# A change to a kernel

A Trainium2 kernel in raw Bass. Each change is traced through the code before it is run; then its result is given, and at the end why.

## The inputs

The reference program's inputs, by name, type and shape:

~~~text
x: float32 [8, 128, 256]
ctx_1024: float32 [8, 128, 128]
L0_xattn_Wq: float32 [256, 2048]
L0_xattn_Wk: float32 [128, 2048]
L0_xattn_Wv: float32 [128, 2048]
L0_xattn_Wo: float32 [2048, 256]
L0_xattn_gq: float32 [128]
L0_xattn_gk: float32 [128]
L0_ffn_gate_W_packed: int32 [2048, 128]
L0_ffn_gate_scales: float32 [2048, 8]
L0_ffn_up_W_packed: int32 [2048, 128]
L0_ffn_up_scales: float32 [2048, 8]
L0_ffn_down_W_packed: int32 [256, 1024]
L0_ffn_down_scales: float32 [256, 64]
~~~

## The kernel

This version passes the check below. Parts that the changes do not touch are left out, as marked.

~~~python
from contextlib import ExitStack
import concourse.bass as bass
from concourse import mybir
from concourse.alu_op_type import AluOpType as ALU
ACT = mybir.ActivationFunctionType
AX_X = mybir.AxisListType.X
F32 = mybir.dt.float32
F16 = mybir.dt.float16
BF16 = mybir.dt.bfloat16
I32 = mybir.dt.int32
U16 = mybir.dt.uint16
P = 128
B, T, DIM = 8, 128, 256
CD = 128
H, D = 16, 128
INNER = H * D
MLP = 2048
BLK = 32
KD = DIM // P
HG = 4
NG = H // HG
NS = B * NG
CH = MLP // (2 * P)
HT = 512
EPS = 1e-5
S_X = 2.0 ** 8
S_W = 2.0 ** 10
S_C = 2.0 ** 7
S_M = 2.0 ** 10
S_Q = 2.0 ** 6
S_K = 2.0 ** 8
S_P = 2.0 ** 10
S_U = 2.0 ** 7
S_F = 2.0 ** 5
S_I = 2.0 ** 3
S_QQ = 2.0 ** 3
FP4_BIAS = 2.0 ** 14
def part(view, n, shape):
    names = "abcd"[:len(shape)]
    sizes = dict(zip(names, shape))
    return view[:, 0:n].rearrange(f"p ({' '.join(names)}) -> p {' '.join(names)}", **sizes)
def need(eng, sem, value):
    if value > 0:
        eng.wait_ge(sem, value)
def xattn_ffn(nc, x, ctx, ctx_t, wq, wk, wv_t, wo, gq, gk, packed, scales, out):
    with ExitStack() as stack:
        def sb(name, shape, dt):
            return stack.enter_context(nc.sbuf_tensor(name, shape, dt))
        def sem(name):
            return stack.enter_context(nc.semaphore(name))
        bank = [stack.enter_context(nc.psum_tensor(f"bank{i}", [P, 512], F32)) for i in range(8)]
        x_sb = sb("x_sb", [P, B, DIM], F32)
        xt_hi = sb("xt_hi", [P, KD, B * T], F16)
        xt_lo = sb("xt_lo", [P, KD, B * T], F16)
        wq_hi = sb("wq_hi", [P, KD, INNER], F16)
        wq_lo = sb("wq_lo", [P, KD, INNER], F16)
        wk_hi = sb("wk_hi", [P, INNER], F16)
        wk_lo = sb("wk_lo", [P, INNER], F16)
        ct_hi = sb("ct_hi", [P, B * T], F16)
        ct_lo = sb("ct_lo", [P, B * T], F16)
        cx_hi = sb("cx_hi", [P, B * CD], F16)
        cx_lo = sb("cx_lo", [P, B * CD], F16)
        m_hi = sb("m_hi", [P, H, DIM], F16)
        m_lo = sb("m_lo", [P, H, DIM], F16)
        ident = sb("ident", [P, P], F32)
        ones = sb("ones", [P, 1], F16)
        ones_b = sb("ones_b", [P, 1], BF16)
        zeros = sb("zeros", [P, P], F16)
        mhalf = sb("mhalf", [P, B], F32)
        gains = sb("gains", [P, 3], F32)
        NF = CH * 3 * DIM
        stage = sb("stage", [P, 2 * NF], F32)
        wq_f = part(stage[:, 0:4096], 4096, (KD, INNER))
        wk_f = stage[:, 4096:6144]
        wv_f = stage[:, 6144:8192]
        wo_f = stage[:, 8192:12288]
        codes = stage[:, 0:NF].bitcast(I32)
        scale_f = stage[:, NF:2 * NF]
        ffn = sb("ffn", [P, 4 * NF], F16)
        wf_hi = ffn[:, 0:2 * NF]
        wf_lo = ffn[:, 2 * NF:4 * NF]
        xn1 = ffn[:, 0:4096].bitcast(F32)
        ct_f = ffn[:, 4096:6144].bitcast(F32)
        cx_f = ffn[:, 6144:8192].bitcast(F32)
        q_ring = sb("q_ring", [P, 2, 2, 512], F16)
        k_ring = sb("k_ring", [P, 2, 2, 512], F16)
        u_ring = sb("u_ring", [P, 2, 2, 512], F16)
        pt_ring = sb("pt_ring", [P, 2, 2, 512], F16)
        q_sq = sb("q_sq", [P, 512], F32)
        q_sq_lo = sb("q_sq_lo", [P, 512], F16)
        k_sq = sb("k_sq", [P, HG, T], F32)
        kn = sb("kn", [P, 2, 512], F32)
        prob = sb("prob", [P, 2, 512], F32)
        pn = sb("pn", [P, 2, 512], F32)
        kms = sb("kms", [P, 4, HG], F32)
        kss = sb("kss", [P, 4, HG], F32)
        k_rstd = sb("k_rstd", [P, 4, HG], F32)
        qms = sb("qms", [P, 4, HG], F32)
        q_rstd = sb("q_rstd", [P, 4, HG], F32)
        neg_top = sb("neg_top", [P, 4, HG], F32)
        den = sb("den", [P, 4, HG], F32)
        rden = sb("rden", [P, 4, HG], F32)
        stats = sb("stats", [P, B, 6], F32)
        mean_var = sb("mean_var", [P, B, 2], F32)
        var_eps = sb("var_eps", [P, B], F32)
        rstd = sb("rstd", [P, B], F32)
        ln2_raw = sb("ln2_raw", [P, 6], F32)
        ln2_small = sb("ln2_small", [P, 4], F32)
        xn2 = sb("xn2", [P, DIM], F32)
        CW = 3 * DIM
        code16 = sb("code16", [P, CW], U16)
        sign16 = sb("sign16", [P, CW], U16)
        sc_hi = sb("sc_hi", [P, CW], BF16)
        sc_lo = sb("sc_lo", [P, CW], F16)
        q_sq_hi = q_sq[:, :].bitcast(BF16).rearrange("p (n two) -> p n two", two=2)[:, :, 1]
        def code_chunk(c):
            return codes[:, c * CW:c * CW + CW].bitcast(U16)
        x_in = [sem(f"x_in{i}") for i in range(2)]
        W_NAMES = ("ct_a", "wk0", "wq0", "wk1", "wq1", "wk2", "wq2", "wk3", "wq3", "cx_a", "ct_b", "cx_b",
                   "wv", "wo0", "wo1")
        w_in = {n: sem(f"{n}_in") for n in W_NAMES}
        gains_in, codes_in, scales_in = sem("gains_in"), sem("codes_in"), sem("scales_in")
        out_done = sem("out_done")
        const_done, gain_done = sem("const_done"), sem("gain_done")
        dve_self = sem("dve_self")
        pool_self = sem("pool_self")
        w_hi = sem("w_hi")
        lo_done = {n: sem(f"{n}_lo_done") for n in W_NAMES[:-3]}
        ln_var, ln_rstd, ln_norm = sem("ln_var"), sem("ln_rstd"), sem("ln_norm")
        ln_turned, ln_hi, ln_lo = sem("ln_turned"), sem("ln_hi"), sem("ln_lo")
        m_prod, m_hi_done, m_lo_done = sem("m_prod"), sem("m_hi_done"), sem("m_lo_done")
        k_proj, k_turned, q_proj, q_sumsq = sem("k_proj"), sem("k_turned"), sem("q_proj"), sem("q_sumsq")
        scores, p_turned, mixed, out_proj = sem("scores"), sem("p_turned"), sem("mixed"), sem("out_proj")
        k_squared, kt_hi, q_squared = sem("k_squared"), sem("kt_hi"), sem("q_squared")
        exps, pt_hi = sem("exps"), sem("pt_hi")
        k_summed, k_meansq, k_normed, kt_lo = sem("k_summed"), sem("k_meansq"), sem("k_normed"), sem("kt_lo")
        q_meansq, q_lo, topped, neg_topped = sem("q_meansq"), sem("q_lo"), sem("topped"), sem("neg_topped")
        q_sq_split = sem("q_sq_split")
        rden_done, pt_lo, u_hi, u_lo = sem("rden_done"), sem("pt_lo"), sem("u_hi"), sem("u_lo")
        residual = sem("residual")
        k_rstd_done, q_rstd_done, p_normed = sem("k_rstd_done"), sem("q_rstd_done"), sem("p_normed")
        coded, signed, joined = sem("coded"), sem("signed"), sem("joined")
        sc_hi_done, sc_lo_done = sem("sc_hi_done"), sem("sc_lo_done")
        hi_decoded, decoded = sem("hi_decoded"), sem("decoded")
        ln2_stats, ln2_mean, ln2_var, ln2_rstd = (sem(f"ln2_{n}") for n in ("stats", "mean", "var", "rstd"))
        ln2_norm, ln2_turned, ln2_hi, ln2_lo = (sem(f"ln2_{n}") for n in ("norm", "turned", "hi", "lo"))
        gate_up, gelued, hidden, h_hi, h_lo = (sem(n) for n in ("gate_up", "gelued", "hidden", "h_hi", "h_lo"))
        down, summed, y_done = sem("down"), sem("summed"), sem("y_done")
        def head_piece(w, g):
            return w[..., 512 * g:512 * g + 512]
        splits = [("ct_a", ct_f[:, 0:2 * T], ct_hi[:, 0:2 * T], ct_lo[:, 0:2 * T], S_C)]
        for g in range(NG):
            splits.append((f"wk{g}", head_piece(wk_f, g), head_piece(wk_hi, g), head_piece(wk_lo, g), S_W))
            splits.append((f"wq{g}", head_piece(wq_f, g), head_piece(wq_hi, g), head_piece(wq_lo, g), S_W))
        splits += [("cx_a", cx_f[:, 0:2 * CD], cx_hi[:, 0:2 * CD], cx_lo[:, 0:2 * CD], S_C),
                   ("ct_b", ct_f[:, 2 * T:], ct_hi[:, 2 * T:], ct_lo[:, 2 * T:], S_C),
                   ("cx_b", cx_f[:, 2 * CD:], cx_hi[:, 2 * CD:], cx_lo[:, 2 * CD:], S_C)]
        order = {piece[0]: n for n, piece in enumerate(splits)}
        GPSIMD_LOWS = ("wq2", "wq3")
        MG = H // 2
        FIRST, LAST = -3, NS + 4
        def valid(t):
            return 0 <= t < NS
        def batch_end(t):
            return 0 <= t < NS - NG and t % NG == NG - 1
        def heads(view):
            return view.rearrange("p (h n) -> p h n", h=HG)
        S_BANK, T_BANK, U_BANK, K_BANK, Q_BANK, O_BANK, R_BANK = (bank[0], bank[1]), *bank[2:8]
        M_BANK = (O_BANK, U_BANK)
        def top(t):
            return R_BANK[:, 8 + HG * (t % 2):8 + HG * (t % 2) + HG]
        LN_PARTS = [(0, 2), (2, 4), (4, 6), (6, 8)]
        def turn_view(s):
            b = S_BANK[(s - 1) % 2] if s < NS else R_BANK
            return b[:, 0:256].rearrange("p (k t) -> p k t", k=KD)
        def ln_view(n):
            if n == 0:
                return U_BANK[:, :].rearrange("p (k t) -> p k t", k=KD), slice(0, 2 * T)
            return turn_view(n + 1), slice(T * (n + 1), T * (n + 2))
        def ln2_view(b):
            return turn_view(NG * b + 10)
        def ln_slot(s):
            return s - 1 if 2 <= s < B else None
        TILES = [(c0 + dc, half, i) for c0 in range(0, CH, 2) for half in range(2) for dc in range(2)
                 for i in range(2)]
        NU = len(TILES)
        GATE, UP = (4, 5), (0, 1)
        SUM = (2, 3, 7, 6)
        def sum_tile(half, t):
            return bank[SUM[2 * half + t // 2]][:, DIM * (t % 2):DIM * (t % 2) + DIM]
        def first_tile(half):
            return next(u for u, x in enumerate(TILES) if x[1] == half)
        def last_tile(half):
            return max(u for u, x in enumerate(TILES) if x[1] == half)
        def slot_part(s):
            for c, base in ((0, 8), (1, 19), (2, 30)):
                if base <= s < base + 6:
                    return c, s - base
            return None
        def slot_weights(s):
            for c, base in ((0, 11), (1, 23)):
                if base <= s < base + 12:
                    return c, (s - base) // 2, (s - base) % 2
            return None
        PART_TILE = {3: 2, 4: 8, 5: 11, 6: 16, 7: 19}
        def tile_parts(u):
            for c, base in PART_TILE.items():
                if base <= u < base + 3:
                    return [(c, 2 * (u - base)), (c, 2 * (u - base) + 1)]
            return []
        block = stack.enter_context(nc.Block())
        @block.sync
        def _(sp):
            x_v = x.rearrange("(b t) n -> t b n", t=T)
            wo_v = wo.rearrange("(h d) n -> d h n", d=D)
            wq_v = wq.rearrange("(k p) n -> p k n", p=P)
            def load(name, dst, src):
                sp.dma_start(dst, src).then_inc(w_in[name], 16)
            def load_wk(g):
                load(f"wk{g}", head_piece(wk_f, g), head_piece(wk, g))
            def load_wq(g):
                load(f"wq{g}", head_piece(wq_f, g), head_piece(wq_v, g))
            def load_wo(i):
                load(f"wo{i}", part(wo_f[:, 2048 * i:2048 * i + 2048], 2048, (8, DIM)),
                     wo_v[:, 8 * i:8 * i + 8, :])
            load("ct_a", ct_f[:, 0:2 * T], ctx_t[:, 0:2 * T])
            load_wk(0)
            load_wq(0)
            load_wk(1)
            load_wq(1)
            load_wk(2)
            load("wv", wv_f, wv_t)
            load_wo(0)
            load_wq(2)
            load_wk(3)
            load_wq(3)
            sp.dma_start(x_sb[:, 2:B, :], x_v[:, 2:B, :]).then_inc(x_in[1], 16)
            cx_v = ctx.rearrange("(b t) c -> t b c", t=T)
            load("cx_a", part(cx_f, 2 * CD, (2, CD)), cx_v[:, 0:2, :])
            load_wo(1)
            load("ct_b", ct_f[:, 2 * T:], ctx_t[:, 2 * T:])
            load("cx_b", part(cx_f[:, 2 * CD:], (B - 2) * CD, (B - 2, CD)), cx_v[:, 2:B, :])
            for g in range(NG):
                sp.wait_ge(lo_done[f"wk{g}"], 1)
                sp.wait_ge(lo_done[f"wq{g}"], 1)
            sp.dma_start(codes, packed).then_inc(codes_in, 16)
            sp.wait_ge(m_prod, MG)
            for i in range(8):
                sp.dma_start(scale_f[16 * i:16 * i + 16, :],
                             scales[i:i + 1, :].broadcast_to([16, NF])).then_inc(scales_in, 16)
            out_v = out.rearrange("(b t) n -> t b n", t=T)
            for b in range(B):
                sp.wait_ge(y_done, b + 1)
                sp.dma_start(out_v[:, b, :], x_sb[:, b, :]).then_inc(out_done, 16)
            sp.wait_ge(out_done, 16 * B)
        @block.gpsimd
        def _(pool):
            nc.gpsimd.memset(ident[:, :], 0.0).then_inc(pool_self, 1)
            nc.gpsimd.memset(mhalf[:, :], -0.5).then_inc(pool_self, 1)
            nc.gpsimd.memset(ones[:, :], 1.0).then_inc(pool_self, 1)
            nc.gpsimd.memset(ones_b[:, :], 1.0).then_inc(pool_self, 1)
            nc.gpsimd.memset(zeros[:, :], 0.0).then_inc(pool_self, 1)
            pool.wait_ge(pool_self, 5)
            nc.gpsimd.affine_select(out=ident[:, :], in_=ident[:, :], compare_op=ALU.not_equal, fill=1.0,
                                    base=0, pattern=[[-1, P]], channel_multiplier=1).then_inc(const_done, 1)
            def ln_root(n):
                pool.wait_ge(ln_var, n + 1)
                a, b = LN_PARTS[n]
                nc.gpsimd.tensor_tensor(rstd[:, a:b], var_eps[:, a:b], mhalf[:, a:b], ALU.pow).then_inc(ln_rstd, 1)
            def ln_norm_tile(t):
                pool.wait_ge(ln_rstd, t // 2 + 1)
                nc.gpsimd.tensor_scalar(xn1[:, DIM * t:DIM * t + DIM], x_sb[:, t, :], mean_var[:, t, 0:1],
                                        rstd[:, t:t + 1], ALU.subtract, ALU.mult).then_inc(ln_norm, 1)
            def low(piece):
                name, src, hi, lo, _ = splits[order[piece]]
                pool.wait_ge(w_hi, order[piece] + 1)
                nc.gpsimd.tensor_tensor(lo, src, hi, ALU.subtract).then_inc(lo_done[name], 1)
            def normalise_weights(t):
                pool.wait_ge(rden_done, t + 1)
                need(pool, p_turned, t - 1)
                nc.gpsimd.tensor_tensor(
                    heads(pn[:, t % 2, :]), heads(prob[:, t % 2, :]),
                    rden[:, t % 4, :].unsqueeze(2).broadcast_to([P, HG, T]), ALU.mult).then_inc(p_normed, 1)
            def square_low(t):
                pool.wait_ge(q_squared, t + 1)
                need(pool, q_sumsq, t)
                nc.gpsimd.tensor_tensor(q_sq_lo[:, :], q_sq[:, :], q_sq_hi, ALU.subtract).then_inc(q_sq_split, 1)
            def key_root(t):
                pool.wait_ge(k_meansq, t + 1)
                nc.gpsimd.tensor_tensor(k_rstd[:, t % 4, :], kms[:, t % 4, :], mhalf[:, 0:HG],
                                        ALU.pow).then_inc(k_rstd_done, 1)
            def query_root(t):
                pool.wait_ge(q_meansq, t + 1)
                nc.gpsimd.tensor_tensor(q_rstd[:, t % 4, :], qms[:, t % 4, :], mhalf[:, 0:HG],
                                        ALU.pow).then_inc(q_rstd_done, 1)
            def ln2_root(b):
                pool.wait_ge(ln2_var, b + 1)
                nc.gpsimd.tensor_tensor(ln2_small[:, 3:4], ln2_small[:, 2:3], mhalf[:, 0:1],
                                        ALU.pow).then_inc(ln2_rstd, 1)
            def ln2_norm_tile(b):
                pool.wait_ge(ln2_rstd, b + 1)
                need(pool, ln2_turned, b)
                nc.gpsimd.tensor_scalar(xn2[:, :], x_sb[:, b, :], ln2_small[:, 0:1], ln2_small[:, 3:4],
                                        ALU.subtract, ALU.mult).then_inc(ln2_norm, 1)
            def weights(c, n, a=0, b=DIM):
                w, sc = ((wf_hi, sc_hi), (wf_lo, sc_lo))[n // 3]
                if n == 0 and a == 0:
                    if c == 0:
                        pool.wait_ge(ln_turned, B - 1)
                    pool.wait_ge(joined, 2 * c + 2)
                    pool.wait_ge(sc_hi_done, c + 1)
                if n == 3 and a == 0:
                    pool.wait_ge(sc_lo_done, c + 1)
                k = slice(DIM * (n % 3) + a, DIM * (n % 3) + b)
                mags = code_chunk(c).bitcast(F16).rearrange("p (two n) -> p two n", two=2)
                dst = w[:, c * 2 * CW:c * 2 * CW + 2 * CW].rearrange("p (two n) -> p two n", two=2)
                ins = nc.gpsimd.tensor_tensor(dst[:, :, k], mags[:, :, k],
                                              sc[:, k].unsqueeze(1).broadcast_to([P, 2, b - a]), ALU.mult)
                if n == 2 and b == DIM:
                    ins.then_inc(hi_decoded, 1)
                if n == 5 and b == DIM:
                    ins.then_inc(decoded, 1)
            ln_root(0)
            for s in range(FIRST, LAST):
                if valid(s - 1):
                    normalise_weights(s - 1)
                if valid(s + 1):
                    square_low(s + 1)
                if valid(s + 3):
# ... lines 330 to 354 left out
        def _(act):
            act.dma_start(x_sb[:, 0:2, :], x.rearrange("(b t) n -> t b n", t=T)[:, 0:2, :]).then_inc(x_in[0], 16)
            act.dma_start(gains[:, 0:1], gq).then_inc(gains_in, 16)
            act.dma_start(gains[:, 1:2], gk).then_inc(gains_in, 16)
            def split(piece):
                name, src, hi, lo, scale = splits[order[piece]]
                act.wait_ge(w_in[name], 16)
                ins = nc.scalar.activation(hi, src, ACT.Copy, scale=scale)
                if name in GPSIMD_LOWS:
                    ins = nc.scalar.activation(src, src, ACT.Copy, scale=scale)
                ins.then_inc(w_hi, 1)
            def ln_high(n):
                act.wait_ge(ln_turned, n + 1)
                src, t = ln_view(n)
                nc.scalar.activation(xt_hi[:, :, t], src, ACT.Copy, scale=S_X).then_inc(ln_hi, 1)
            def m_high(i):
                act.wait_ge(m_prod, i + 1)
                nc.scalar.activation(m_hi[:, 2 * i:2 * i + 2, :],
                                     M_BANK[i % 2][:, :].rearrange("p (h n) -> p h n", h=2),
                                     ACT.Copy, scale=S_M).then_inc(m_hi_done, 1)
            def weights_high(t):
                act.wait_ge(p_turned, t + 1)
                need(act, mixed, t - 1)
                nc.scalar.activation(pt_ring[:, t % 2, 0, :], T_BANK[:, :], ACT.Copy, scale=S_P).then_inc(pt_hi, 1)
            def mix_high(t):
                act.wait_ge(mixed, t + 1)
                need(act, out_proj, t - 1)
                nc.scalar.activation(u_ring[:, t % 2, 0, :], U_BANK[:, :], ACT.Copy,
                                     scale=S_U / (S_C * S_P)).then_inc(u_hi, 1)
            def exponentials(t):
                act.wait_ge(neg_topped, t + 1)
                need(act, p_normed, t - 1)
                for i in range(HG):
                    h = slice(T * i, T * i + T)
                    ins = nc.scalar.activation(prob[:, t % 2, h], S_BANK[t % 2][:, h], ACT.Exp,
                                               scale=q_rstd[:, t % 4, i:i + 1], bias=neg_top[:, t % 4, i:i + 1],
                                               accum_out=den[:, t % 4, i:i + 1])
                ins.then_inc(exps, 1)
            def keys_high(t):
                act.wait_ge(k_turned, t + 1)
                need(act, scores, t - 1)
                nc.scalar.activation(k_ring[:, t % 2, 0, :], T_BANK[:, :], ACT.Copy, scale=S_K).then_inc(kt_hi, 1)
            def square_keys(t):
                act.wait_ge(k_proj, t + 1)
                need(act, k_summed, t)
                nc.scalar.activation(k_sq[:, :, :].rearrange("p h d -> p (h d)"), K_BANK[:, :],
                                     ACT.Square, scale=1.0 / (S_W * S_C)).then_inc(k_squared, 1)
            def queries_high(t):
                act.wait_ge(q_proj, t + 1)
                need(act, scores, t - 1)
                nc.scalar.activation(q_ring[:, t % 2, 0, :], Q_BANK[:, :], ACT.Copy,
                                     scale=gains[:, 2:3])
            def square_queries(t):
                act.wait_ge(q_proj, t + 1)
                need(act, q_sumsq, t)
                nc.scalar.activation(q_sq[:, :], Q_BANK[:, :], ACT.Square,
                                     scale=S_QQ / (S_W * S_X)).then_inc(q_squared, 1)
            def ln2_high(b):
                act.wait_ge(ln2_turned, b + 1)
                nc.scalar.activation(xt_hi[:, :, T * b:T * b + T], ln2_view(b), ACT.Copy,
                                     scale=S_X).then_inc(ln2_hi, 1)
            def scales_high(c):
                if c == 0:
                    act.wait_ge(scales_in, 16 * 8)
                need(act, hi_decoded, c)
                need(act, sc_lo_done, c)
                nc.scalar.activation(sc_hi[:, :], scale_f[:, c * CW:c * CW + CW], ACT.Copy,
                                     scale=S_F * FP4_BIAS).then_inc(sc_hi_done, 1)
            def gelu(u):
                act.wait_ge(gate_up, u + 1)
                if u < 2:
                    act.wait_ge(p_normed, NS - 1 + u)
                else:
                    act.wait_ge(hidden, u - 1)
                nc.scalar.activation(prob[:, u % 2, :], bank[GATE[u % 2]][:, :], ACT.Gelu_apprx_tanh,
                                     scale=1.0 / (S_F * S_X)).then_inc(gelued, 1)
            def hidden_high(u):
                act.wait_ge(hidden, u + 1)
                if u < 2:
                    act.wait_ge(mixed, NS - 1 + u)
                else:
                    act.wait_ge(down, u - 1)
                nc.scalar.activation(pt_ring[:, u % 2, 0, :], bank[UP[u % 2]][:, :], ACT.Copy).then_inc(h_hi, 1)
            for piece in ("ct_a", "wk0", "wq0", "wk1"):
                split(piece)
# ... lines 440 to 495 left out
        @block.vector
        def _(dve):
            link_n = [0]
            def link(ins):
                link_n[0] += 1
                ins.then_inc(dve_self, 1)
                dve.wait_ge(dve_self, link_n[0])
            def ln_stats(n):
                a, b = LN_PARTS[n]
                dve.wait_ge(x_in[min(n, 1)], 16)
                for i in range(a, b):
                    ins = nc.vector.bn_stats(stats[:, i, :], x_sb[:, i, :])
                link(ins)
                for i in range(a, b):
                    ins = nc.vector.bn_aggr(mean_var[:, i, :], stats[:, i, :])
                link(ins)
                nc.vector.tensor_scalar(var_eps[:, a:b], mean_var[:, a:b, 1], EPS, None, ALU.add).then_inc(ln_var, 1)
            def ln_norm_tile(t):
                dve.wait_ge(ln_rstd, 1)
                nc.vector.tensor_scalar(xn1[:, DIM * t:DIM * t + DIM], x_sb[:, t, :], mean_var[:, t, 0:1],
                                        rstd[:, t:t + 1], ALU.subtract, ALU.mult).then_inc(ln_norm, 1)
            def ln_low(n):
                dve.wait_ge(ln_hi, n + 1)
                src, t = ln_view(n)
                nc.vector.scalar_tensor_tensor(out=xt_lo[:, :, t], in0=src, scalar=S_X, in1=xt_hi[:, :, t],
                                               op0=ALU.mult, op1=ALU.subtract).then_inc(ln_lo, 1)
            def split(piece):
                name, src, hi, lo, scale = splits[order[piece]]
                dve.wait_ge(w_hi, order[piece] + 1)
                nc.vector.scalar_tensor_tensor(out=lo, in0=src, scalar=scale, in1=hi, op0=ALU.mult,
                                               op1=ALU.subtract).then_inc(lo_done[name], 1)
            def m_low(i):
                dve.wait_ge(m_hi_done, i + 1)
                nc.vector.scalar_tensor_tensor(
                    out=m_lo[:, 2 * i:2 * i + 2, :], in0=M_BANK[i % 2][:, :].rearrange("p (h n) -> p h n", h=2),
                    scalar=S_M, in1=m_hi[:, 2 * i:2 * i + 2, :], op0=ALU.mult,
                    op1=ALU.subtract).then_inc(m_lo_done, 1)
            q_c2 = (float(D) ** -0.5 / (S_Q * S_K)) ** 2
            k_c2 = (1.0 / (S_W * S_C)) ** 2
            def normalise_keys(t):
                dve.wait_ge(k_rstd_done, t + 1)
                need(dve, k_turned, t - 1)
                nc.vector.tensor_tensor(heads(kn[:, t % 2, :]), heads(K_BANK[:, :]),
                                        k_rstd[:, t % 4, :].unsqueeze(2).broadcast_to([P, HG, D]),
                                        ALU.mult).then_inc(k_normed, 1)
            def row_tops(t):
                dve.wait_ge(scores, t + 1)
                dve.wait_ge(q_sumsq, t + 1)
                nc.vector.reduce_max(top(t), heads(S_BANK[t % 2][:, :]), AX_X).then_inc(topped, 1)
            def negate_tops(t):
                dve.wait_ge(topped, t + 1)
                dve.wait_ge(q_rstd_done, t + 1)
                nc.vector.scalar_tensor_tensor(out=neg_top[:, t % 4, :], in0=top(t), scalar=-1.0,
                                               in1=q_rstd[:, t % 4, :], op0=ALU.mult,
                                               op1=ALU.mult).then_inc(neg_topped, 1)
            def row_sums(t):
                dve.wait_ge(exps, t + 1)
                nc.vector.reciprocal(rden[:, t % 4, :], den[:, t % 4, :]).then_inc(rden_done, 1)
            def weights_low(t):
                dve.wait_ge(pt_hi, t + 1)
                nc.vector.scalar_tensor_tensor(out=pt_ring[:, t % 2, 1, :], in0=T_BANK[:, :], scalar=S_P,
                                               in1=pt_ring[:, t % 2, 0, :], op0=ALU.mult,
                                               op1=ALU.subtract).then_inc(pt_lo, 1)
            def queries_low(t):
                dve.wait_ge(q_squared, t + 1)
                nc.vector.scalar_tensor_tensor(out=q_ring[:, t % 2, 1, :], in0=Q_BANK[:, :], scalar=gains[:, 2:3],
                                               in1=q_ring[:, t % 2, 0, :], op0=ALU.mult,
                                               op1=ALU.subtract).then_inc(q_lo, 1)
            def sum_keys(t):
                dve.wait_ge(k_squared, t + 1)
                nc.vector.reduce_sum(kss[:, t % 4, :], k_sq[:, :, :], AX_X).then_inc(k_summed, 1)
            def key_means(t):
                dve.wait_ge(k_summed, t + 1)
                nc.vector.tensor_scalar(kms[:, t % 4, :], kss[:, t % 4, :], 1.0 / (D * k_c2), EPS / k_c2,
                                        ALU.mult, ALU.add).then_inc(k_meansq, 1)
            def keys_low(t):
                dve.wait_ge(kt_hi, t + 1)
                nc.vector.scalar_tensor_tensor(out=k_ring[:, t % 2, 1, :], in0=T_BANK[:, :], scalar=S_K,
                                               in1=k_ring[:, t % 2, 0, :], op0=ALU.mult,
                                               op1=ALU.subtract).then_inc(kt_lo, 1)
            def mix_low(t):
                dve.wait_ge(u_hi, t + 1)
                nc.vector.scalar_tensor_tensor(out=u_ring[:, t % 2, 1, :], in0=U_BANK[:, :],
                                               scalar=S_U / (S_C * S_P), in1=u_ring[:, t % 2, 0, :],
                                               op0=ALU.mult, op1=ALU.subtract).then_inc(u_lo, 1)
            def query_means(t):
                dve.wait_ge(q_sumsq, t + 1)
                nc.vector.tensor_scalar(qms[:, t % 4, :], R_BANK[:, 0:HG], 1.0 / (D * q_c2 * S_QQ * S_QQ),
                                        EPS / q_c2, ALU.mult, ALU.add).then_inc(q_meansq, 1)
            def add_attention(b):
                dve.wait_ge(out_proj, NG * b + NG)
                nc.vector.scalar_tensor_tensor(out=x_sb[:, b, :], in0=O_BANK[:, 0:DIM], scalar=1.0 / (S_M * S_U),
                                               in1=x_sb[:, b, :], op0=ALU.mult, op1=ALU.add).then_inc(residual, 1)
            def ln2_moments(b):
                dve.wait_ge(residual, b + 1)
                nc.vector.bn_stats(ln2_raw[:, :], x_sb[:, b, :]).then_inc(ln2_stats, 1)
            def ln2_variance(b):
                dve.wait_ge(ln2_stats, b + 1)
                need(dve, ln2_norm, b)
                nc.vector.bn_aggr(ln2_small[:, 0:2], ln2_raw[:, :]).then_inc(ln2_mean, 1)
                dve.wait_ge(ln2_mean, b + 1)
                nc.vector.tensor_scalar(ln2_small[:, 2:3], ln2_small[:, 1:2], EPS, None,
                                        ALU.add).then_inc(ln2_var, 1)
            def ln2_low(b):
                dve.wait_ge(ln2_hi, b + 1)
                cols = slice(T * b, T * b + T)
                nc.vector.scalar_tensor_tensor(out=xt_lo[:, :, cols], in0=ln2_view(b), scalar=S_X,
                                               in1=xt_hi[:, :, cols], op0=ALU.mult,
                                               op1=ALU.subtract).then_inc(ln2_lo, 1)
            def signs(c, n):
                need(dve, joined, 2 * c + n)
                mask, up = ((0x08, 12), (0x80, 8))[n]
                nc.vector.tensor_scalar(sign16[:, :], code16[:, :], mask, up, ALU.bitwise_and,
                                        ALU.logical_shift_left)
            def magnitude(c, n):
                mask, up = ((0x07, 9), (0x70, 5))[n]
                nc.vector.tensor_scalar(code_chunk(c)[:, CW * n:CW * n + CW], code16[:, :], mask, up,
                                        ALU.bitwise_and, ALU.logical_shift_left).then_inc(signed, 1)
            def join(c, n):
                dve.wait_ge(signed, 2 * c + n + 1)
                dst = code_chunk(c)[:, CW * n:CW * n + CW]
                nc.vector.tensor_tensor(dst, dst, sign16[:, :], ALU.bitwise_or).then_inc(joined, 1)
            def decode(c, n):
# ... lines 619 to 629 left out
                else:
                    dve.wait_ge(sc_hi_done, c + 1)
                    need(dve, decoded, c)
                    nc.vector.scalar_tensor_tensor(out=sc_lo[:, :], in0=scale_f[:, c * CW:c * CW + CW],
                                                   scalar=S_F * FP4_BIAS, in1=sc_hi[:, :], op0=ALU.mult,
                                                   op1=ALU.subtract).then_inc(sc_lo_done, 1)
            def hide(u):
                dve.wait_ge(gelued, u + 1)
                up = bank[UP[u % 2]]
                nc.vector.scalar_tensor_tensor(out=up[:, :], in0=up[:, :], scalar=S_I / (S_F * S_X),
                                               in1=prob[:, u % 2, :], op0=ALU.mult,
                                               op1=ALU.mult).then_inc(hidden, 1)
            def hidden_low(u):
                dve.wait_ge(h_hi, u + 1)
                nc.vector.tensor_tensor(pt_ring[:, u % 2, 1, :], bank[UP[u % 2]][:, :], pt_ring[:, u % 2, 0, :],
                                        ALU.subtract).then_inc(h_lo, 1)
            def finish(half):
                for t in range(4):
                    dve.wait_ge(summed, 2 * half + t // 2 + 1)
                    b = 4 * half + t
                    nc.vector.scalar_tensor_tensor(out=x_sb[:, b, :], in0=sum_tile(half, t),
                                                   scalar=1.0 / (S_F * S_I), in1=x_sb[:, b, :],
                                                   op0=ALU.mult, op1=ALU.add).then_inc(y_done, 1)
            ln_stats(0)
            split("ct_a")
            ln_norm_tile(0)
            ln_norm_tile(1)
            split("wk0")
            split("wq0")
            dve.wait_ge(gains_in, 32)
            nc.vector.scalar_tensor_tensor(out=gains[:, 2:3], in0=gains[:, 0:1], scalar=S_Q / (S_W * S_X),
                                           in1=gains[:, 1:2], op0=ALU.mult, op1=ALU.mult).then_inc(gain_done, 1)
            for s in range(FIRST, LAST):
                if batch_end(s - 5):
                    add_attention((s - 5) // NG)
                if valid(s + 2):
                    normalise_keys(s + 2)
                if valid(s - 2):
                    weights_low(s - 2)
                if valid(s):
                    row_tops(s)
                if valid(s + 1):
                    queries_low(s + 1)
                if valid(s):
                    negate_tops(s)
                if valid(s + 3):
                    sum_keys(s + 3)
                if batch_end(s - 6):
                    ln2_variance((s - 6) // NG)
                if valid(s + 3):
                    key_means(s + 3)
                if ln_slot(s):
                    ln_low(ln_slot(s))
                if batch_end(s - 7):
                    ln2_low((s - 7) // NG)
                if valid(s + 2):
                    keys_low(s + 2)
                part_s = slot_part(s)
                if part_s:
                    decode(*part_s)
                if valid(s - 3):
                    mix_low(s - 3)
                if batch_end(s - 5):
                    ln2_moments((s - 5) // NG)
                if valid(s):
                    row_sums(s)
                if valid(s + 1):
                    query_means(s + 1)
                if s == -3:
                    ln_low(0)
                    split("wk1")
                if s == -2:
                    split("wq1")
                    m_low(0)
                    m_low(1)
                    split("wk2")
                    ln_stats(1)
                if s == -1:
                    split("wk3")
                    m_low(2)
                    m_low(3)
                if s == 0:
                    m_low(4)
                    m_low(5)
                    split("cx_a")
                if s == 1:
                    m_low(6)
                    m_low(7)
                if s in (2, 4):
                    ln_stats(s // 2 + 1)
                if s == 3:
                    split("ct_b")
                if s == 5:
                    split("cx_b")
                if s == NS + 1:
                    hide(0)
                    hidden_low(0)
                if s == NS + 2:
                    hide(1)
                    hidden_low(1)
            add_attention(B - 1)
            ln2_moments(B - 1)
            ln2_variance(B - 1)
            for u in range(2, NU):
# ... lines 734 to 746 left out
        def _(pe):
            def three(dst, a, b, first=True, last=True):
                (a_hi, a_lo), (b_hi, b_lo) = a, b
                nc.tensor.matmul(dst, a_hi, b_hi, start=first, stop=False)
                nc.tensor.matmul(dst, a_hi, b_lo, start=False, stop=False)
                return nc.tensor.matmul(dst, a_lo, b_hi, start=False, stop=last)
            def ln_turn(n):
                dst, t = ln_view(n)
                tiles = range(t.start // T, t.stop // T)
                pe.wait_ge(ln_norm, tiles[-1] + 1)
                if n:
                    pe.wait_ge(exps, n + 1)
                for k in range(KD):
                    for j, b in enumerate(tiles):
                        ins = nc.tensor.transpose(dst[:, k, T * j:T * j + T],
                                                  xn1[:, DIM * b + P * k:DIM * b + P * k + P], ident[:, :])
                ins.then_inc(ln_turned, 1)
            def m_product(i):
                if i >= 2:
                    pe.wait_ge(m_lo_done, i - 1)
                pe.wait_ge(w_in["wv"], 16)
                pe.wait_ge(w_in["wo0" if i < 4 else "wo1"], 16)
                for t in range(2):
                    h = 2 * i + t
                    ins = nc.tensor.matmul(M_BANK[i % 2][:, DIM * t:DIM * t + DIM],
                                           wv_f[:, CD * h:CD * h + CD], wo_f[:, DIM * h:DIM * h + DIM],
                                           start=True, stop=True)
                ins.then_inc(m_prod, 1)
            def ln2_turn(b):
                pe.wait_ge(ln2_norm, b + 1)
                need(pe, ln2_lo, b)
                if b < B - 2:
                    pe.wait_ge(exps, NG * b + 10)
                else:
                    pe.wait_ge(neg_topped, NS)
                for k in range(KD):
                    ins = nc.tensor.transpose(ln2_view(b)[:, k, :],
                                              xn2[:, :].rearrange("p (f two) -> p two f", two=2)[:, k, :],
                                              ident[:, :])
                ins.then_inc(ln2_turned, 1)
            def turn_weights(t):
                pe.wait_ge(p_normed, t + 1)
                if valid(t + 3):
                    pe.wait_ge(kt_lo, t + 4)
                else:
                    pe.wait_ge(kt_lo, NS)
                    pe.wait_ge(pt_lo, t)
                for i in range(HG):
                    h = slice(T * i, T * i + T)
                    ins = nc.tensor.transpose(T_BANK[:, h], pn[:, t % 2, h], ident[:, :])
                ins.then_inc(p_turned, 1)
            def turn_keys(t):
                pe.wait_ge(k_normed, t + 1)
                need(pe, kt_lo, t)
                need(pe, pt_lo, t - 3)
                for i in range(HG):
                    h = slice(T * i, T * i + T)
                    ins = nc.tensor.transpose(T_BANK[:, h], kn[:, t % 2, h], ident[:, :])
                ins.then_inc(k_turned, 1)
            def score(t):
                pe.wait_ge(q_lo, t + 1)
                pe.wait_ge(kt_lo, t + 1)
                need(pe, exps, t - 1)
                if ln_slot(t - 1):
                    pe.wait_ge(ln_lo, ln_slot(t - 1) + 1)
                if batch_end(t - 8):
                    pe.wait_ge(ln2_lo, (t - 8) // NG + 1)
                r = t % 2
                for i in range(HG):
                    h = slice(T * i, T * i + T)
                    ins = three(S_BANK[r][:, h], (q_ring[:, r, 0, h], q_ring[:, r, 1, h]),
                                (k_ring[:, r, 0, h], k_ring[:, r, 1, h]))
                ins.then_inc(scores, 1)
            def mix(t):
                pe.wait_ge(pt_lo, t + 1)
                need(pe, u_lo, t)
                if t == 0:
                    pe.wait_ge(lo_done["cx_a"], 1)
                    pe.wait_ge(m_lo_done, MG)
                if t == 2 * NG:
                    pe.wait_ge(lo_done["cx_b"], 1)
                c = slice(CD * (t // NG), CD * (t // NG) + CD)
                three(U_BANK[:, :], (cx_hi[:, c], cx_lo[:, c]),
                      (pt_ring[:, t % 2, 0, :], pt_ring[:, t % 2, 1, :])).then_inc(mixed, 1)
            def project_keys(t):
                need(pe, k_normed, t)
                need(pe, k_squared, t)
                b, g = t // NG, t % NG
                if t < NG:
                    pe.wait_ge(lo_done[f"wk{g}"], 1)
                if t in (0, 2 * NG):
                    pe.wait_ge(lo_done["ct_b" if t else "ct_a"], 1)
                c, w = slice(T * b, T * b + T), slice(512 * g, 512 * g + 512)
                three(K_BANK[:, :], (ct_hi[:, c], ct_lo[:, c]), (wk_hi[:, w], wk_lo[:, w])).then_inc(k_proj, 1)
            def project_out(t):
                pe.wait_ge(u_lo, t + 1)
# ... lines 843 to 845 left out
                if g == 0:
                    need(pe, residual, b)
                for i in range(HG):
                    h = slice(T * i, T * i + T)
                    ins = three(O_BANK[:, 0:DIM], (u_ring[:, t % 2, 0, h], u_ring[:, t % 2, 1, h]),
                                (m_hi[:, HG * g + i, :], m_lo[:, HG * g + i, :]),
                                g == 0 and i == 0, g == NG - 1 and i == HG - 1)
                ins.then_inc(out_proj, 1)
            def project_queries(t):
# ... lines 855 to 861 left out
                c = slice(T * b, T * b + T)
                for i in range(HG):
                    w = slice(D * (HG * g + i), D * (HG * g + i) + D)
                    for k in range(KD):
                        ins = three(Q_BANK[:, T * i:T * i + T], (wq_hi[:, k, w], wq_lo[:, k, w]),
                                    (xt_hi[:, k, c], xt_lo[:, k, c]), k == 0, k == KD - 1)
                ins.then_inc(q_proj, 1)
            def sum_queries(t):
                pe.wait_ge(q_sq_split, t + 1)
                need(pe, q_meansq, t)
                need(pe, neg_topped, t)
                for i in range(HG):
                    h = slice(T * i, T * i + T)
                    nc.tensor.matmul(R_BANK[:, i:i + 1], q_sq_hi[:, h], ones_b[:, :], start=True, stop=False)
                    ins = nc.tensor.matmul(R_BANK[:, i:i + 1], q_sq_lo[:, h], ones[:, :], start=False, stop=True)
                ins.then_inc(q_sumsq, 1)
            def gates_and_ups(u):
                c, half, i = TILES[u]
                if u == 0:
                    pe.wait_ge(ln2_lo, B // 2)
                    pe.wait_ge(k_normed, NS)
                    pe.wait_ge(exps, NS - 1)
                elif u == 1:
                    pe.wait_ge(q_lo, NS)
                    pe.wait_ge(q_squared, NS)
                    pe.wait_ge(exps, NS)
                else:
                    pe.wait_ge(gelued, u - 1)
# ... lines 890 to 964 left out
def kernel(**inputs):
# ... lines 966 to 969 left out
    def columns(w):
        return w.T.reshape(w.shape[1], CH, P, 2).transpose(0, 1, 3, 2).reshape(w.shape[1], CH, 2 * P)
# ... lines 972 to 991 left out
    args = [nc.dram_tensor(n, v.shape, mybir.dt.from_np(v.dtype), kind="ExternalInput").ap()
            for n, v in arrays.items()]
    out = nc.dram_tensor("out", (B * T, DIM), F32, kind="ExternalOutput").ap()
# ... lines 995 to 998 left out
~~~

## The check

Each version is built for the chip and then run in the instruction-level simulator with its race detector on. The run must end, and the outputs must be finite and agree with the reference within bounds. A version can fail by a data race, a semaphore race, a deadlock, NaN or inf, wrong values, a read of memory that it has not written, or a refusal by the build. The simulator fills memory that was never written with NaN and refuses most reads of bytes that still belong to an earlier tile.

## Change 1, to the kernel above

~~~diff
--- before.py
+++ after.py
@@ -276,19 +276,19 @@
                 pool.wait_ge(w_hi, order[piece] + 1)
                 nc.gpsimd.tensor_tensor(lo, src, hi, ALU.subtract).then_inc(lo_done[name], 1)
             def normalise_weights(t):
-                pool.wait_ge(rden_done, t + 1)
+                pool.wait_ge(exps, t + 1)
                 need(pool, p_turned, t - 1)
                 nc.gpsimd.tensor_tensor(
                     heads(pn[:, t % 2, :]), heads(prob[:, t % 2, :]),
-                    rden[:, t % 4, :].unsqueeze(2).broadcast_to([P, HG, T]), ALU.mult).then_inc(p_normed, 1)
+                    den[:, t % 4, :].unsqueeze(2).broadcast_to([P, HG, T]), ALU.mult).then_inc(p_normed, 1)
             def square_low(t):
                 pool.wait_ge(q_squared, t + 1)
                 need(pool, q_sumsq, t)
                 nc.gpsimd.tensor_tensor(q_sq_lo[:, :], q_sq[:, :], q_sq_hi, ALU.subtract).then_inc(q_sq_split, 1)
             def key_root(t):
-                pool.wait_ge(k_meansq, t + 1)
-                nc.gpsimd.tensor_tensor(k_rstd[:, t % 4, :], kms[:, t % 4, :], mhalf[:, 0:HG],
-                                        ALU.pow).then_inc(k_rstd_done, 1)
+                pool.wait_ge(k_summed, t + 1)
+                nc.gpsimd.tensor_scalar(k_rstd[:, t % 4, :], kss[:, t % 4, :], EPS, -0.5,
+                                        ALU.add, ALU.pow).then_inc(k_rstd_done, 1)
             def query_root(t):
                 pool.wait_ge(q_meansq, t + 1)
                 nc.gpsimd.tensor_tensor(q_rstd[:, t % 4, :], qms[:, t % 4, :], mhalf[:, 0:HG],
@@ -393,12 +393,13 @@
             def keys_high(t):
                 act.wait_ge(k_turned, t + 1)
                 need(act, scores, t - 1)
-                nc.scalar.activation(k_ring[:, t % 2, 0, :], T_BANK[:, :], ACT.Copy, scale=S_K).then_inc(kt_hi, 1)
+                nc.scalar.activation(k_ring[:, t % 2, 0, :], T_BANK[:, :], ACT.Copy,
+                                     scale=S_K / (S_W * S_C)).then_inc(kt_hi, 1)
             def square_keys(t):
                 act.wait_ge(k_proj, t + 1)
                 need(act, k_summed, t)
                 nc.scalar.activation(k_sq[:, :, :].rearrange("p h d -> p (h d)"), K_BANK[:, :],
-                                     ACT.Square, scale=1.0 / (S_W * S_C)).then_inc(k_squared, 1)
+                                     ACT.Square, scale=float(D) ** -0.5 / (S_W * S_C)).then_inc(k_squared, 1)
             def queries_high(t):
                 act.wait_ge(q_proj, t + 1)
                 need(act, scores, t - 1)
@@ -531,7 +532,6 @@
                     scalar=S_M, in1=m_hi[:, 2 * i:2 * i + 2, :], op0=ALU.mult,
                     op1=ALU.subtract).then_inc(m_lo_done, 1)
             q_c2 = (float(D) ** -0.5 / (S_Q * S_K)) ** 2
-            k_c2 = (1.0 / (S_W * S_C)) ** 2
             def normalise_keys(t):
                 dve.wait_ge(k_rstd_done, t + 1)
                 need(dve, k_turned, t - 1)
@@ -548,9 +548,6 @@
                 nc.vector.scalar_tensor_tensor(out=neg_top[:, t % 4, :], in0=top(t), scalar=-1.0,
                                                in1=q_rstd[:, t % 4, :], op0=ALU.mult,
                                                op1=ALU.mult).then_inc(neg_topped, 1)
-            def row_sums(t):
-                dve.wait_ge(exps, t + 1)
-                nc.vector.reciprocal(rden[:, t % 4, :], den[:, t % 4, :]).then_inc(rden_done, 1)
             def weights_low(t):
                 dve.wait_ge(pt_hi, t + 1)
                 nc.vector.scalar_tensor_tensor(out=pt_ring[:, t % 2, 1, :], in0=T_BANK[:, :], scalar=S_P,
@@ -564,13 +561,10 @@
             def sum_keys(t):
                 dve.wait_ge(k_squared, t + 1)
                 nc.vector.reduce_sum(kss[:, t % 4, :], k_sq[:, :, :], AX_X).then_inc(k_summed, 1)
-            def key_means(t):
-                dve.wait_ge(k_summed, t + 1)
-                nc.vector.tensor_scalar(kms[:, t % 4, :], kss[:, t % 4, :], 1.0 / (D * k_c2), EPS / k_c2,
-                                        ALU.mult, ALU.add).then_inc(k_meansq, 1)
             def keys_low(t):
                 dve.wait_ge(kt_hi, t + 1)
-                nc.vector.scalar_tensor_tensor(out=k_ring[:, t % 2, 1, :], in0=T_BANK[:, :], scalar=S_K,
+                nc.vector.scalar_tensor_tensor(out=k_ring[:, t % 2, 1, :], in0=T_BANK[:, :],
+                                               scalar=S_K / (S_W * S_C),
                                                in1=k_ring[:, t % 2, 0, :], op0=ALU.mult,
                                                op1=ALU.subtract).then_inc(kt_lo, 1)
             def mix_low(t):
@@ -676,8 +670,6 @@
                     sum_keys(s + 3)
                 if batch_end(s - 6):
                     ln2_variance((s - 6) // NG)
-                if valid(s + 3):
-                    key_means(s + 3)
                 if ln_slot(s):
                     ln_low(ln_slot(s))
                 if batch_end(s - 7):
@@ -691,8 +683,6 @@
                     mix_low(s - 3)
                 if batch_end(s - 5):
                     ln2_moments((s - 5) // NG)
-                if valid(s):
-                    row_sums(s)
                 if valid(s + 1):
                     query_means(s + 1)
                 if s == -3:
~~~

### Trace

1. Inventory, in diff order.
 - `normalise_weights`: waits `exps` instead of `rden_done`; the broadcast operand becomes `den` instead of `rden`; the op stays `ALU.mult`.
 - `key_root`: waits `k_summed`; a `tensor_scalar` on `kss` with immediates EPS and -0.5 (add, pow) writes `k_rstd`.
 - `keys_high`: scale becomes S_K/(S_W*S_C).
 - `square_keys`: scale becomes D^-0.5/(S_W*S_C).
 - `k_c2` is removed. `row_sums` (`exps` wait, `rden_done`) is removed.
 - `key_means` (`k_summed` wait, `k_meansq`) is removed.
 - `keys_low`: scale becomes S_K/(S_W*S_C).
 - The two DVE loop calls go.

2. Do the new sources have writers? `den[:, t % 4, i]` is written by `accum_out` in `exponentials(t)` for i = 0..3, and the last of the four activations carries `.then_inc(exps, 1)`. ScalarE is a strict FIFO, and the increment rides on the fourth engine instruction. For t = 0 the pool waits `exps` >= 1, for t = 31 it waits 32. `prob` comes from the same activations. `kss` is written by `sum_keys(t)`, which raises `k_summed` to t+1, exactly what `key_root(t)` awaits. `rden` and `kms` are now unwritten, and no printed line reads them.

3. Can `den` be overwritten before the pool reads it? Slot t % 4 is reused by `exponentials(t+4)`, which needs `p_normed` >= t+3. For t = 0, `exponentials(4)` waits `p_normed` >= 3, so `normalise_weights(0)` has signalled. The pool increments `p_normed` once per step in loop order. At the end, t = 27 is covered by `exponentials(31)` waiting for 30. This closes.

4. Can `kss` be overwritten while the pool reads it? `sum_keys(t+4)` runs in DVE step s = t+1. Earlier on that queue, at s = t-2, `normalise_keys(t)` executes `dve.wait_ge(k_rstd_done, t + 1)`. For t = 0 that is s = -2, ahead of `sum_keys(4)` at s = 1; for t = 12, s = 10 against 13; for t = 27, s = 25 against 28. The pool's read is complete before the write. The write side of `k_rstd` is also spaced: `key_root(t+4)` follows `k_summed` t+5, issued at s = t+1, after `normalise_keys(t)` at s = t-2. Completion of that earlier DVE read is asked for by the chain: `turn_keys(t)` waits `k_normed`, leading to `keys_low(t)` waiting `kt_hi` on DVE at s = t-2. Closed.

5. Which waits left with the removed blocks? `row_sums(t)` held DVE on `exps` t+1. At the next step DVE does `row_tops(t+1)`, which writes R_BANK and reads the other S bank under `scores` >= t+2 and `q_sumsq` >= t+2. `weights_low(t)` at s = t+2 waits `pt_hi`, which follows `p_turned`, `p_normed` and now `exps`. `negate_tops(t+4)` rewrites `neg_top` slot t % 4 at s = t+4, behind that `weights_low(t)`, so the read by `exponentials(t)` is over. `hide(0)` writes a bank in UP only after `gelued` >= 1, and `gelu(0)` sits on ScalarE behind its own waits. `key_means(t)` held only `k_summed`, raised by DVE itself.

6. Is there a new deadlock? `rden_done` and `k_meansq` lose their only printed increments, and both printed waits on them are gone too. The pool's new waits are met strictly earlier in each chain. No cycle is visible; lines 330 to 354 are left out, but the printed helpers carry the waits.

7. Is the key arithmetic the same? Before: kms = (mean + EPS)/k_c2 with k_c2 = (2^-17)^2, so `k_rstd` = rstd * 2^-17, and kn came out at unit scale times S_K later. Now `k_sq` = K^2/(D * 2^34), its sum is the mean square, plus EPS, to the power -0.5, gives true rstd. `kn` = K_BANK * rstd is 2^17 times larger, in F32, which holds it. Both `keys_high` and `keys_low` scale by S_K/2^17, so hi and lo match each other and the old value. No other printed reader takes `kn` or `k_rstd`. The operands are SBUF F32 [P, 4] on GPSIMD, so no PSUM access appears; pow was already in use there through `tensor_tensor`. The Trainium skill does not say whether pow takes an immediate there.

8. Is the softmax normalisation the same? Before, `rden` was the `reciprocal` of `den`, and prob * rden gives prob/den. Now the operand is `den` and the line ends `ALU.mult`, so pn = prob * den. `reciprocal` was deleted with `row_sums`. Does any later stage divide? `weights_high` scales by S_P, `mix_high` by S_U/(S_C*S_P), and `add_attention` by 1/(S_M*S_U): all constants, none per row. So each head's row is off by den^2. `den` lies between 1 (the row maximum contributes exp(0)) and 128. With an illustrative den of 17 the weights are 289 times too large.

9. Does a later step hide the error? The inflated attention is added into `x_sb` by `add_attention`, and `finish` adds the feed-forward result onto that same `x_sb` and stores it. The second layer norm rescales only the feed-forward branch, so the residual carries the error to `out`. The factor also differs per row and head.

10. Could it overflow F16 first? pn * S_P exceeds 65504 only when a row has den above about 64, meaning nearly flat scores over 128 keys. `u_ring` holds 128 * u, so overflow needs |u| above about 511. With unit-scale normalised queries and keys, den is around 15 to 35 and u has a spread of tens to about a hundred, so finite values are likelier; the values of the inputs and gains are not printed, so inf cannot be excluded.

11. Weighing: slot reuse, semaphores and key scaling close. The missing reciprocal is certain on every schedule: multiplication by `den` where division is needed. The forecast is finite but wrong outputs, with F16 overflow to inf as the lesser possibility.

Verdict before the run: it gives wrong values (chance of passing: 2 in 100).

### Result

The version was refused by the build.

~~~text
AssertionError: tensor_scalar on nc.gpsimd: op0=add and op1=pow must each be one of bypass, add, subtract, mult, max, min, is_equal, is_gt, is_ge, is_le, is_lt, the Pool engine's TENSOR_SCALAR op set (neuron-cc: NCC_IXCG966 "Instruction engine check failed (Pool)"; a bit-vector op pair is a Vector-engine-only form there, NCC_IBIR766). not_equal and the bit-vector ops run on nc.vector.tensor_scalar; divide, pow, mod and abs_max on neither engine's tensor_scalar
  line 985, in kernel: xattn_ffn(nc, *args, out)
  line 256, in xattn_ffn: @block.gpsimd
  line 330, in _: key_root(s + 3)
  line 290, in key_root: nc.gpsimd.tensor_scalar(k_rstd[:, t % 4, :], kss[:, t % 4, :], EPS, -0.5,
~~~

## Trying a fix

The build refuses `key_root`: its new `nc.gpsimd.tensor_scalar` has op0=add and op1=pow, and pow is outside the Pool set that the message lists; it adds that neither engine's `tensor_scalar` takes pow. The change set this off by folding `key_means` and the root into one instruction. The repair can add EPS with a legal op and take the root with `tensor_tensor` and `mhalf`, as `query_root` takes its root. Both stay on Pool, through `kms`, with `k_meansq` between them, so the Vector work stays removed. No other printed `tensor_scalar` on Pool uses pow. The refusal also hides the fault of step 8: `normalise_weights` multiplies by `den`. Pool can form `rden` as `den` to the power -1 from a constant tile, ordered by `rden_done`, without bringing `row_sums` back.

~~~diff
--- before.py
+++ after.py
@@ -68,4 +68,5 @@
         zeros = sb("zeros", [P, P], F16)
         mhalf = sb("mhalf", [P, B], F32)
+        mone = sb("mone", [P, HG], F32)
         gains = sb("gains", [P, 3], F32)
         NF = CH * 3 * DIM
@@ -258,8 +259,9 @@
             nc.gpsimd.memset(ident[:, :], 0.0).then_inc(pool_self, 1)
             nc.gpsimd.memset(mhalf[:, :], -0.5).then_inc(pool_self, 1)
+            nc.gpsimd.memset(mone[:, :], -1.0).then_inc(pool_self, 1)
             nc.gpsimd.memset(ones[:, :], 1.0).then_inc(pool_self, 1)
             nc.gpsimd.memset(ones_b[:, :], 1.0).then_inc(pool_self, 1)
             nc.gpsimd.memset(zeros[:, :], 0.0).then_inc(pool_self, 1)
-            pool.wait_ge(pool_self, 5)
+            pool.wait_ge(pool_self, 6)
             nc.gpsimd.affine_select(out=ident[:, :], in_=ident[:, :], compare_op=ALU.not_equal, fill=1.0,
                                     base=0, pattern=[[-1, P]], channel_multiplier=1).then_inc(const_done, 1)
@@ -278,8 +280,11 @@
             def normalise_weights(t):
                 pool.wait_ge(exps, t + 1)
+                nc.gpsimd.tensor_tensor(rden[:, t % 4, :], den[:, t % 4, :], mone[:, :],
+                                        ALU.pow).then_inc(rden_done, 1)
+                pool.wait_ge(rden_done, t + 1)
                 need(pool, p_turned, t - 1)
                 nc.gpsimd.tensor_tensor(
                     heads(pn[:, t % 2, :]), heads(prob[:, t % 2, :]),
-                    den[:, t % 4, :].unsqueeze(2).broadcast_to([P, HG, T]), ALU.mult).then_inc(p_normed, 1)
+                    rden[:, t % 4, :].unsqueeze(2).broadcast_to([P, HG, T]), ALU.mult).then_inc(p_normed, 1)
             def square_low(t):
                 pool.wait_ge(q_squared, t + 1)
@@ -288,6 +293,9 @@
             def key_root(t):
                 pool.wait_ge(k_summed, t + 1)
-                nc.gpsimd.tensor_scalar(k_rstd[:, t % 4, :], kss[:, t % 4, :], EPS, -0.5,
-                                        ALU.add, ALU.pow).then_inc(k_rstd_done, 1)
+                nc.gpsimd.tensor_scalar(kms[:, t % 4, :], kss[:, t % 4, :], EPS, None,
+                                        ALU.add).then_inc(k_meansq, 1)
+                pool.wait_ge(k_meansq, t + 1)
+                nc.gpsimd.tensor_tensor(k_rstd[:, t % 4, :], kms[:, t % 4, :], mhalf[:, 0:HG],
+                                        ALU.pow).then_inc(k_rstd_done, 1)
             def query_root(t):
                 pool.wait_ge(q_meansq, t + 1)
~~~

The add is in the listed set, and pow returns to the `tensor_tensor` form that already built; `rden` is again the reciprocal. Each new Pool result is awaited before its use. Reuse of `kms` is ordered through `k_rstd_done` and `k_summed`, and reuse of `rden` through `p_normed` and `exps`. The sixth memset is counted, and `mone` takes 16 bytes per partition. The remaining risk is an unseen use of `pool_self`, or an ordering lost with `row_sums`; both look small. Chance of passing: 88 in 100.

The patched version passed the check.

The pass confirms that the combined patch builds and gives right values; it was not run on a chip. It cures the refusal. No run tested the `rden` lines alone, so the wrong values of step 8 rest on arithmetic. The patch gives up the single-instruction key root: Pool now adds, waits on `k_meansq`, then takes the root. Restoring `row_sums` on Vector would also supply `rden`, but would take back that removal.

## Why change 1 failed

The deciding rule comes from the builder's message: an ALU op is legal for an engine's instruction form only if it is in that form's own set. Before the change, Vector's `key_means` did the scaling and the EPS add with `ALU.mult` and `ALU.add`. Pool then took only the root, through `tensor_tensor` with `mhalf`, so no `tensor_scalar` carried `ALU.pow`.

On a chip. The build refuses this version, so no program exists and nothing reaches a chip.

The trace in hindsight. Step 7 saw the risk and let it go. It noted that "pow was already in use there through `tensor_tensor`", left open whether the immediate form was legal, and step 11 then listed no refusal among the outcomes. Legality in one instruction form was let stand for another.

The printed code offered a hint, not proof. Before the change all four Pool roots (`ln_root`, `key_root`, `query_root`, `ln2_root`) used `tensor_tensor` with the constant tile `mhalf`, and the printed Pool `tensor_scalar` calls used only `ALU.subtract` and `ALU.mult`. A tile filled with -0.5 is odd if an immediate would do.

Step 8 found a second fault by arithmetic: `pn` was `prob` times `den`. No run reached it, because a refusal comes before any value. The patched version multiplies by `rden` again. The slot counts of steps 3 and 4 and the key scaling of step 7 hold on recount.

To carry over. When a change fuses ops into a different instruction form, check each ALU op against that form's own set on that engine: `pow` accepted in a Pool `tensor_tensor` says nothing about a Pool `tensor_scalar`. An open question of op legality belongs in the final ranking, even beside a certain value fault, because a refusal by the build would come before any value.
